# A change to a kernel

A Trainium2 kernel in Tile. Each change is traced through the code before it is run; then its result is given, and at the end why.

## The inputs

From the reference program:

~~~python
kernel_name = 'mk_adaln_d2_jaxref_r8_daa2c0'
~~~

The reference program's inputs, by name, type and shape:

~~~text
L0_attn_hidden_states: float32 [8, 512, 256]
L0_attn_w_qkv: float32 [256, 384]
L0_attn_k_pos: float32 [8, 16, 8]
L0_attn_v_pos: float32 [8, 16, 8]
L0_attn_k_cw1: float32 [128, 128]
L0_attn_k_cb1: float32 [128]
L0_attn_k_cw2: float32 [128, 8]
L0_attn_k_cb2: float32 [8]
L0_attn_v_cw1: float32 [128, 128]
L0_attn_v_cb1: float32 [128]
L0_attn_v_cw2: float32 [128, 8]
L0_attn_v_cb2: float32 [8]
L0_attn_mem_ck: float32 [8, 1, 8]
L0_attn_mem_cv: float32 [8, 1, 8]
L0_attn_w_gate: float32 [256, 96]
L0_attn_b_gate: float32 [96]
L0_attn_w_out: float32 [256, 256]
L0_ffn_gate_weight: float32 [32, 128, 256]
L0_ffn_up_weight: float32 [32, 128, 256]
L0_ffn_down_weight: float32 [32, 256, 128]
L0_ffn_topk_idx: int32 [2048, 4]
L0_ffn_topk_weight: float32 [2048, 4]
L0_c: float32 [8, 256]
L0_wmod: float32 [256, 1536]
L1_attn_c_attn_w: float32 [256, 768]
L1_attn_c_attn_b: float32 [768]
L1_attn_c_proj_w: float32 [256, 256]
L1_attn_c_proj_b: float32 [256]
L1_attn_cam_gate: float32 [128]
L1_attn_cam_w0: float32 [1]
L1_attn_cam_w1: float32 [1]
L1_ffn_ln_w: float32 [256]
L1_ffn_ff_ln_w: float32 [256]
L1_ffn_wq: float32 [256, 2048]
L1_ffn_wk: float32 [256, 512]
L1_ffn_wv: float32 [256, 512]
L1_ffn_wo: float32 [2048, 256]
L1_ffn_wg: float32 [256, 16]
L1_ffn_w1: float32 [16, 256, 256]
L1_ffn_w3: float32 [16, 256, 256]
L1_ffn_w2: float32 [16, 256, 256]
L1_c: float32 [8, 256]
L1_wmod: float32 [256, 1536]
~~~

## The kernel

This version passes the check below. Parts that the changes do not touch are left out, as marked.

~~~python
from contextlib import ExitStack
import numpy as np
import concourse.bass as bass
import concourse.tile as tile
from concourse import mybir
from concourse.masks import make_identity
from concourse._compat import with_exitstack
F32 = mybir.dt.float32
I32 = mybir.dt.int32
BF16 = mybir.dt.bfloat16
U32 = mybir.dt.uint32
AF = mybir.ActivationFunctionType
ALU = mybir.AluOpType
AX = mybir.AxisListType
PSUM = bass.MemoryType.PSUM
P = 128
B, S, D = 8, 512, 256
NT = S // P
NEG = -1.0e30
BIG = 3.0e38
EPS = 1e-5
H0, KV0, G0, DH0 = 32, 8, 4, 8
BLK = 16
NBLK = S // BLK
WIN = 64
# ... lines 26 to 32 left out
GROUPS = [range(0, B - 2), range(B - 2, B)]
R1 = [len(g) * NT * K1 + E1 for g in GROUPS]
def shape_constants():
# ... lines 36 to 49 left out
    same = p[:, None] // BLK == p[None, :] // BLK
# ... lines 51 to 54 left out
    masks.append(np.where(ok, 0.0, NEG))
    masks.append(np.where(ok & ((p[:, None] >= 64) | (p[None, :] >= 64)), 0.0, NEG))
    c["masks"] = np.stack(masks, axis=1)
    beta = np.arange(12)[None, :] - p[:, None] // BLK
# ... lines 59 to 73 left out
def laid_out(x):
# ... lines 75 to 85 left out
    a["pos"] = np.tile(np.concatenate(pos, axis=1), (P // BLK, 1))
    a["cw1"] = np.stack([np.tile(x[f"L0_attn_{n}_cw1"].reshape(BLK, DH0, P), (P // BLK, 1, 1)) for n in "kv"], axis=1)
    a["cb1"] = np.stack([x[f"L0_attn_{n}_cb1"] for n in "kv"], axis=1)
    a["kcw2"] = np.tile(x["L0_attn_k_cw2"], (1, 16))
    a["kcb2"] = np.tile(x["L0_attn_k_cb2"], 16)[:, None]
    a["vcw2"] = np.tile(x["L0_attn_v_cw2"], (1, G0))
    a["vcb2"] = np.tile(x["L0_attn_v_cb2"], G0)[None, :]
# ... lines 93 to 98 left out
    def chunks(m):
        return m.reshape(m.shape[0], 2, P, m.shape[2]).transpose(0, 2, 1, 3).reshape(m.shape[0], P, -1)
# ... lines 101 to 116 left out
    a["wo2"] = x["L1_ffn_wo"].reshape(2, 2, 2, 4, DH2, D).transpose(0, 3, 1, 2, 4, 5).reshape(2048, D)
    w1, w3, w2 = (chunks(x[f"L1_ffn_{n}"]).reshape(E1, P, 2, D) for n in ("w1", "w3", "w2"))
    a["we1"] = np.concatenate([np.stack([w1, w3], axis=3).reshape(E1, P, 4 * D), w2.reshape(E1, P, 2 * D)], axis=2)
    return {k: np.ascontiguousarray(v) for k, v in a.items()}
@with_exitstack
def program(ctx: ExitStack, tc: tile.TileContext, a: dict, out: bass.AP):
    nc = tc.nc
    turn = [0]
    def evac(o, i, pattern="VA"):
        turn[0] += 1
        if pattern[turn[0] % len(pattern)] == "V":
            nc.vector.tensor_copy(o, i)
        else:
            nc.scalar.copy(o, i)
    def load(pool, name, src=None, shape=None):
        src = a[name] if src is None else src
        t = pool.tile(list(shape or src.shape), src.dtype, name=name, tag=name)
        nc.sync.dma_start(t, src)
        return t
    def load_k(pool, name, queue=None):
        src = a[name]
        t = pool.tile([P, src.shape[0] // P, src.shape[1]], F32, name=name, tag=name)
        (queue or nc.sync).dma_start(t, src.rearrange("(k p) m -> p k m", p=P))
        return t
    def load_rows(pool, name):
        n = a[name].shape[1]
        t = pool.tile([P, n], F32, name=name, tag=name)
        nc.sync.dma_start(t, a[name].to_broadcast([P, n]))
        return t
    keep = ctx.enter_context(tc.tile_pool(name="keep", bufs=1))
    dp = ctx.enter_context(tc.tile_pool(name="dram", bufs=1, space=bass.MemoryType.DRAM))
    spill = [dp.tile([P, NT, D], F32, name=f"spill{b}", tag=f"spill{b}") for b in range(B)]
    spill2 = [dp.tile([P, NT, D], F32, name=f"spill2{b}", tag=f"spill2{b}") for b in range(B)]
    xs, ex = [], {}
    ident = keep.tile([P, P], F32, name="ident", tag="ident")
    make_identity(nc, ident)
    mhalf = keep.tile([P, NT], F32, name="mhalf", tag="mhalf")
# ... lines 154 to 156 left out
    none = keep.tile([P, 1], F32, name="none", tag="none")
    nc.gpsimd.memset(none, 0.0)
    ones_b = keep.tile([P, P], BF16, name="ones_b", tag="ones_b")
    nc.gpsimd.memset(ones_b, 1.0)
    lowtri_b = keep.tile([P, P], BF16, name="lowtri_b", tag="lowtri_b")
    nc.gpsimd.memset(lowtri_b, 1.0)
    nc.gpsimd.affine_select(lowtri_b, lowtri_b, pattern=[[-1, P]], compare_op=ALU.is_ge, fill=0.0, base=0, channel_multiplier=1)
    rows1 = [[dp.tile([n * P, D], F32, name=f"rows1_{w}{g}", tag=f"rows1_{w}{g}") for w in "xy"] for g, n in enumerate(R1)]
    for (xd, _), n in zip(rows1, R1):
# ... lines 166 to 169 left out
    with tc.tile_pool(name="modw", bufs=2) as mw, tc.tile_pool(name="modp", bufs=2, space=PSUM) as mp:
        for n in ("L0", "L1"):
            cT = mw.tile([P, 2, B], F32, name="cT", tag="cT")
            nc.sync.dma_start(cT, a[f"{n}_cT"].rearrange("(k p) b -> p k b", p=P))
            wm = mw.tile([P, 2, 6 * D], F32, name="wm", tag="wm")
            nc.sync.dma_start(wm, a[f"{n}_wmod"].rearrange("(k p) m -> p k m", p=P))
            sc = mw.tile([P, 2, B], F32, name="sc", tag="sc")
            nc.scalar.activation(sc, cT, AF.Silu)
            mt = keep.tile([P, 12, B], F32, name=f"modt_{n}", tag=f"modt_{n}")
            pt = mp.tile([P, 12, B], F32, name="pmt", tag="pmt")
# ... lines 180 to 185 left out
            mr = mw.tile([B, 6 * D], F32, name="modr", tag="modr")
            for j in range(3):
                pr = mp.tile([B, 512], F32, name="pmr", tag="pmr")
# ... lines 189 to 193 left out
            for j in (2, 5):
                v = mr[:, j * D:(j + 1) * D]
                sg = mw.tile([B, D], F32, name="sg", tag="sg")
                nc.vector.tensor_scalar(sg, v, 0.0, 2.0, ALU.is_ge, ALU.mult)
                ab = mw.tile([B, D], F32, name="ab", tag="ab")
                nc.vector.scalar_tensor_tensor(ab, v, -1.0, v, ALU.mult, ALU.max)
                nc.vector.tensor_scalar(ab, ab, 0.25, None, ALU.max)
                nc.vector.scalar_tensor_tensor(v, sg, -1.0, ab, ALU.add, ALU.mult)
            mod_t.append(mt)
            md = dp.tile([B, 6 * D], F32, name=f"modr_{n}", tag=f"modr_{n}")
            nc.sync.dma_start(md, mr)
            mod_r.append(md)
    def mod_rows(layer, b, first, n, pool, name):
        t = pool.tile([P, n * D], F32, name=name, tag=name)
        nc.sync.dma_start(t, mod_r[layer][b:b + 1, first * D:(first + n) * D].to_broadcast([P, n * D]))
        return t
    def rsqrt(pool, v, name):
        r = pool.tile([P, NT], F32, name=name, tag=name)
        nc.gpsimd.tensor_scalar(r, v, EPS, None, ALU.add)
        nc.gpsimd.tensor_tensor(r, r, mhalf, ALU.pow)
        return r
    def layer_norm(pool, xb):
        st = pool.tile([P, NT, 6], F32, name="ln_st", tag="ln_st")
        mv = pool.tile([P, NT, 2], F32, name="ln_mv", tag="ln_mv")
        for i in range(NT):
            nc.vector.bn_stats(st[:, i, :], xb[:, i, :])
            nc.vector.bn_aggr(mv[:, i, :], st[:, i, :])
        r = rsqrt(pool, mv[:, :, 1], "ln_r")
        xn = pool.tile([P, NT, D], F32, name="xn", tag="xn")
        for i in range(NT):
            nc.vector.tensor_scalar(xn[:, i, :], xb[:, i, :], mv[:, i, 0:1], r[:, i:i + 1], ALU.subtract, ALU.mult)
        return xn
    def features_first(xn, hT, psum, scale, shift=None):
        for k in range(2):
            pt = psum.tile([P, 512], F32, name="pT", tag="T")
            for i in range(NT):
                nc.tensor.transpose(pt[:, i * P:(i + 1) * P], xn[:, i, k * P:(k + 1) * P], ident)
            if shift is None:
                nc.vector.tensor_scalar(hT[:, k, :], pt, scale[k], None, ALU.mult)
            else:
                nc.vector.tensor_scalar(hT[:, k, :], pt, scale[k], shift[k], ALU.mult, ALU.add)
    def modulated(layer, half, b):
        mt, j = mod_t[layer], 6 * half
        return [mt[:, j + 2 + k, b:b + 1] for k in range(2)], [mt[:, j + k, b:b + 1] for k in range(2)]
    def attention0():
        with ExitStack() as cx:
            cp = cx.enter_context(tc.tile_pool(name="a0c", bufs=1))
            pS = cx.enter_context(tc.tile_pool(name="a0S", bufs=7, space=PSUM))
            pO = cx.enter_context(tc.tile_pool(name="a0O", bufs=1, space=PSUM))
# ... lines 243 to 248 left out
            nsin0 = cp.tile([P, NT, 4], F32, name="nsin0", tag="nsin0")
            nc.vector.tensor_scalar(nsin0, sin0, -1.0, None, ALU.mult)
            m1000 = cp.tile([P, 1], F32, name="m1000", tag="m1000")
            nc.gpsimd.memset(m1000, -1000.0)
            mb = cp.tile([P, 5, P], BF16, name="mb", tag="mb")
            idb = cp.tile([P, P], BF16, name="idb", tag="idb")
            nc.vector.tensor_copy(idb, ident)
            OWN, OLD, OLD0, WM, WM0 = range(5)
            NX = 5
            XA = [cp.tile([P, 2, G0, 4, 32], F32, name=f"XA{n}", tag=f"XA{n}") for n in range(NX)]
            XB = cp.tile([P, 2, G0, 4, 32], F32, name="XB", tag="XB")
            for t in XA + [XB]:
                nc.gpsimd.memset(t, 0.0)
            XK = [cp.tile([P, 2, 2, 4, 32], F32, name=f"XK{n}", tag=f"XK{n}") for n in range(2)]
            with tc.tile_pool(name="a0t", bufs=1) as tp:
# ... lines 264 to 267 left out
            KT = [cp.tile([P, 2, 2, 64 + S], F32, name=f"KT{n}", tag=f"KT{n}") for n in range(2)]
            V0 = [cp.tile([P, NT, 8, 48], F32, name=f"V0{n}", tag=f"V0{n}") for n in range(2)]
            V1 = [cp.tile([P, NT, 8, 32], F32, name=f"V1{n}", tag=f"V1{n}") for n in range(2)]
            VC = [cp.tile([P, 2, 4, 32], F32, name=f"VC{n}", tag=f"VC{n}") for n in range(2)]
# ... lines 272 to 278 left out
            wk = cx.enter_context(tc.tile_pool(name="a0w", bufs=2))
            wk1 = cx.enter_context(tc.tile_pool(name="a0w1", bufs=1))
            pp = cx.enter_context(tc.tile_pool(name="a0p", bufs=8))
            def bank(name):
                return pS.tile([P, 512], F32, name=name, tag="S")
            def rows(hq, w=32):
                return slice(32 * hq, 32 * hq + w)
            state = {}
            def prologue(b):
                st = state[b] = {}
                xb = st["x"] = wk.tile([P, NT, D], F32, name="xb", tag="xb")
                nc.sync.dma_start(xb, a["x"][b].rearrange("(i p) d -> p i d", p=P))
                xn = layer_norm(wk1, xb)
                hT = wk1.tile([P, 2, S], F32, name="hT", tag="hT")
                for k in range(2):
                    pt = bank("pT")
                    for i in range(NT):
                        nc.tensor.transpose(pt[:, i * P:(i + 1) * P], xn[:, i, k * P:(k + 1) * P], ident)
                    scale, shift = modulated(0, 0, b)
                    nc.vector.tensor_scalar(hT[:, k, :], pt, scale[k], shift[k], ALU.mult, ALU.add)
                st["ga"] = mod_rows(0, b, 2, 1, wk, "ga")
                yield
                qs = st["qs"] = wk1.tile([P, 2, S], F32, name="qs", tag="qs")
                for c in range(2):
                    pq = bank("pq")
                    for k in range(2):
                        nc.tensor.matmul(pq, wtok[:, k, c * P:(c + 1) * P], hT[:, k, :], start=k == 0, stop=k == 1)
                    nc.scalar.activation(qs[:, c, :], pq, AF.Copy, scale=SC0)
                yield
                kt, v0, v1 = KT[b % 2], V0[b % 2], V1[b % 2]
                kvp = wk1.tile([P, NT, P], F32, name="kvp", tag="kvp")
                gt = st["gt"] = wk.tile([P, NT, 2, 16, 3], F32, name="gt", tag="gt")
                for i in range(NT):
                    pk = bank("pk")
                    for k in range(2):
                        nc.tensor.matmul(pk[:, :480], hT[:, k, i * P:(i + 1) * P], wtok[:, k, :], start=k == 0, stop=k == 1)
                    r1 = wk.tile([P, 40, 4, 2], F32, name="r1", tag="r1")
                    r2 = wk.tile([P, 40, 4, 2], F32, name="r2", tag="r2")
# ... lines 317 to 344 left out
                for w in range(2):
                    xk = wk1.tile([P, NT, DH0, KV0, 8], F32, name="xk", tag="xk")
# ... lines 347 to 359 left out
                    hw = wk1.tile([P, KV0, NBLK], F32, name="hid", tag=f"hid{w}")
# ... lines 361 to 364 left out
                    )
                    hid.append(hw)
                    yield
                bc = st["bc"] = wk1.tile([P, 2, 16, NBLK], F32, name="bc", tag="bc")
# ... lines 369 to 371 left out
                ckr = wk1.tile([P, 2, 4, NBLK], F32, name="ckr", tag="ckr")
# ... lines 373 to 383 left out
                cv = wk1.tile([P, 2, 4, DH0], F32, name="cv", tag="cv")
# ... lines 385 to 391 left out
            def choose(b, i):
# ... lines 393 to 398 left out
                def turned(x, name, bufs, act=True):
                    o = wk.tile([P, 2, G0, P], F32, name=name, tag=name, bufs=bufs)
                    for hh in range(2):
                        pt = bank("pt")
                        for g in range(G0):
                            nc.tensor.transpose(pt[:, g * P:(g + 1) * P], x[:, hh, g].rearrange("p q s -> p (q s)"), ident)
                        nc.scalar.copy(o[:, hh].rearrange("p g t -> p (g t)"), pt)
                    return o
                qT = turned(xa, "qT", 2)
                sc = wk1.tile([P, 2, G0, 4, NBLK], F32, name="sc", tag="sc")
# ... lines 409 to 416 left out
                mx = wk.tile([P, H0], F32, name="mx", tag="mx")
                nc.vector.tensor_reduce(mx, scn, AX.X, ALU.max)
                imp = wk1.tile([P, KV0, NBLK], F32, name="imp", tag="imp")
# ... lines 420 to 427 left out
                im = wk.tile([P, KV0], F32, name="im", tag="im")
                nc.vector.tensor_reduce(im, imp, AX.X, ALU.max)
                nc.vector.tensor_scalar(im, im, 0.25, -1000.0, ALU.mult, ALU.max)
                ie = wk1.tile([P, KV0, NBLK], F32, name="ie", tag="ie")
                nc.vector.scalar_tensor_tensor(ie, imp, 0.25, im.unsqueeze(2).to_broadcast([P, KV0, NBLK]), ALU.mult, ALU.subtract)
                nc.scalar.activation(ie, ie, AF.Exp)
                thr = wk.tile([P, KV0], F32, name="thr", tag="thr")
# ... lines 435 to 439 left out
                if i:
                    m8 = wk.tile([P, KV0, 8], F32, name="m8", tag="m8")
                    top = wk1.tile([P, KV0, NBLK], F32, name="top", tag="top")
# ... lines 443 to 447 left out
                rep = wk1.tile([P, KV0, nb], F32, name="rep", tag="rep")
# ... lines 449 to 453 left out
                bm = wk1.tile([P, 2, G0, 4, nb], F32, name="bm", tag="bm")
                old = wk.tile([P, 2, G0, 4], F32, name="old", tag="old")
# ... lines 456 to 490 left out
                bw = wk1.tile([P, H0, nw], F32, name="bw", tag="bw")
                nc.gpsimd.tensor_tensor(bw, bmn[:, :, nb - nw:], band[:, 12 - nw:].unsqueeze(1).to_broadcast([P, H0, nw]), ALU.add)
                mw = wk.tile([P, H0], F32, name="mw", tag="mw")
# ... lines 494 to 501 left out
                mfn = wk.tile([P, 2, G0, 4], F32, name="mfn", tag="mfn")
                nc.vector.tensor_reduce(mfn.rearrange("p a g q -> p (a g q)"), bmn, AX.X, ALU.max)
                xs_ = [xa]
                if i >= 2:
                    xb = XB
                    nc.gpsimd.tensor_copy(xb.rearrange("p a g q s -> p (a g q) s")[:, :, :DH0], xa.rearrange("p a g q s -> p (a g q) s")[:, :, :DH0])
                    xs_.append(xb)
                for t, x in enumerate(xs_):
                    m = min(16, nb - 16 * t)
# ... lines 511 to 517 left out
            def attend(b, i):
# ... lines 519 to 522 left out
                ao = wk.tile([P, 2, 16, DH0], F32, name="ao", tag="ao")
                pending = []
                def epilogue(hh, po):
                    so = wk1.tile([P, G0, P], F32, name="so", tag="so")
                    nc.scalar.copy(so.rearrange("p g t -> p (g t)"), po)
                    pt = bank("pto")
                    for g in range(G0):
                        nc.tensor.transpose(pt[:, g * P:(g + 1) * P], so[:, g, :], ident)
                    o = pt.rearrange("p (n s) -> p n s", s=32)[:, :, :27].rearrange("p n (r e) -> p n r e", r=3)
                    rs = wk.tile([P, 16, 3], F32, name="rs", tag="rs")
                    nc.vector.reciprocal(rs, o[:, :, :, 8])
                    nc.vector.tensor_tensor(rs, rs, st["gt"][:, i, hh], ALU.mult)
                    tm = wk.tile([P, 16, 3, DH0], F32, name="tm", tag="tm")
# ... lines 536 to 538 left out
                    if hh:
# ... lines 540 to 543 left out
                        aT = wk.tile([P, 2, P], F32, name="aT", tag="aT")
# ... lines 545 to 548 left out
                        ty = wk.tile([P, D], F32, name="ty", tag="ty")
                        nc.vector.tensor_tensor(ty, py[:, :D], st["ga"], ALU.mult)
                        nc.gpsimd.tensor_tensor(st["x"][:, i, :], st["x"][:, i, :], ty, ALU.add)
                        nc.sync.dma_start(spill[b][:, i, :], st["x"][:, i, :])
                def values(hh, j, pe, po):
                    if j is None:
                        nc.tensor.matmul(po, vc[:, hh].rearrange("p q s -> p (q s)"), ecT[:, hh].rearrange("p g t -> p (g t)"), start=True, stop=False, skip_group_check=True)
                        return
                    for hq in range(4):
                        h = 4 * hh + hq
                        if j >= 0:
                            nc.tensor.matmul(po[rows(hq), :], v0[:, j, h, 9:41], pe[hq], start=False, stop=False, skip_group_check=True)
                        else:
                            for w in range(2):
                                v = v0[:, i, h, :32] if w else v1[:, i, h, :]
                                nc.tensor.matmul(
                                    po[rows(hq), :].rearrange("p (g w t) -> p w g t", g=G0, w=2)[:, w], v, pe[hq][:, w * 256:(w + 1) * 256].rearrange("p (g t) -> p g t", g=G0),
                                    start=False, stop=w == 1, skip_group_check=True)
                def flush():
                    while pending:
                        f, *args = pending.pop(0)
                        f(*args)
                for hh in range(2):
                    po = None
                    for j in list(range(i + 1)) + [-1]:
                        ps = [bank("pf") for _ in range(4)]
# ... lines 575 to 597 left out
                        for hq in range(4):
                            e = pp.tile([P, 512], F32, name="e", tag="e")
                            nc.scalar.activation(e, ps[hq], AF.Exp, scale=SC0)
                            pe.append(e)
                        flush()
                        if po is None:
                            po = pO.tile([P, 512], F32, name="po", tag="O")
                            pending.append((values, hh, None, None, po))
                        pending.append((values, hh, j, pe, po))
                        yield
                    pending.append((epilogue, hh, po))
                flush()
                yield
            def interleave(*gens):
                gens = [g for g in gens if g is not None]
                while gens:
                    for g in list(gens):
                        if next(g, StopIteration) is StopIteration:
                            gens.remove(g)
            interleave(prologue(0))
            interleave(choose(0, 0))
            pro = None
            for b in range(B):
                for i in range(NT):
                    nxt = choose(b, i + 1) if i + 1 < NT else choose(b + 1, 0) if b + 1 < B else None
                    interleave(attend(b, i), nxt, prologue(b + 1) if i == 2 and b + 1 < B else None)
    def ffn0():
        with ExitStack() as cx:
            cp = cx.enter_context(tc.tile_pool(name="f0c", bufs=1))
            wk = cx.enter_context(tc.tile_pool(name="f0w", bufs=2))
            wp = cx.enter_context(tc.tile_pool(name="f0e", bufs=3))
            pg = cx.enter_context(tc.tile_pool(name="f0g", bufs=2, space=PSUM))
            po = cx.enter_context(tc.tile_pool(name="f0o", bufs=2, space=PSUM))
            pT = cx.enter_context(tc.tile_pool(name="f0T", bufs=2, space=PSUM))
            nt = B0 * NT
            ti = cp.tile([P, nt, K0], I32, name="ti", tag="ti")
            nc.sync.dma_start(ti, a["tki"].rearrange("(n p) k -> p n k", p=P))
            tw = cp.tile([P, nt, K0], F32, name="tw", tag="tw")
            nc.sync.dma_start(tw, a["tkw"].rearrange("(n p) k -> p n k", p=P))
            tf = cp.tile([P, nt, K0], F32, name="tf", tag="tf")
            nc.vector.tensor_copy(tf, ti)
            wexp = cp.tile([P, nt, E0], F32, name="wexp", tag="wexp")
            full = [P, nt, E0]
            for k in range(K0):
                dst = wexp if k == 0 else wk.tile(full, F32, name="wtmp", tag="wtmp")
# ... lines 643 to 647 left out
            for b in range(B0):
                xn = layer_norm(wk, xs[b])
                hT = cp.tile([P, 2, S], F32, name=f"f0h{b}", tag=f"f0h{b}")
                features_first(xn, hT, pT, *modulated(0, 1, b))
                hTs.append(hT)
                ys.append(cp.tile([P, NT, D], F32, name=f"f0y{b}", tag=f"f0y{b}"))
            for e in range(E0):
                we = wp.tile([P, 768], F32, name="we", tag="we")
                nc.sync.dma_start(we, a["we0"][e])
                for b in range(B0):
                    g = pg.tile([P, 512], F32, name="g", tag="g")
                    u = pg.tile([P, 512], F32, name="u", tag="u")
# ... lines 660 to 662 left out
                    sg = wk.tile([P, S], F32, name="sg", tag="sg", bufs=3)
                    nc.scalar.activation(sg, g, AF.Silu)
                    nc.vector.tensor_tensor(sg, sg, u, ALU.mult)
                    for i in range(NT):
                        if i % 2 == 0:
                            o = po.tile([P, 2, D], F32, name="o", tag="o")
                        nc.tensor.matmul(o[:, i % 2, :], sg[:, i * P:(i + 1) * P], we[:, 512:768], start=True, stop=True)
                        w = wexp[:, b * NT + i, e:e + 1]
                        y = ys[b][:, i, :]
# ... lines 672 to 680 left out
    def attention1():
        with ExitStack() as cx:
            cp = cx.enter_context(tc.tile_pool(name="a1c", bufs=1))
            wk = cx.enter_context(tc.tile_pool(name="a1w", bufs=2))
            hp = cx.enter_context(tc.tile_pool(name="a1h", bufs=3))
            pmm = cx.enter_context(tc.tile_pool(name="a1mm", bufs=3, space=PSUM))
            pS = cx.enter_context(tc.tile_pool(name="a1S", bufs=2, space=PSUM))
            pT = cx.enter_context(tc.tile_pool(name="a1T", bufs=3, space=PSUM))
# ... lines 689 to 691 left out
            lw = cp.tile([P, 1], F32, name="lw", tag="lw")
# ... lines 693 to 697 left out
            def probabilities(lhs, rhs, dst):
                for i in range(NT):
                    ti = slice(i * P, (i + 1) * P)
                    ps = pS.tile([P, 512], F32, name="ps", tag="S")
                    for k, (l, r) in enumerate(zip(lhs, rhs)):
                        nc.tensor.matmul(ps, l[:, ti], r, start=k == 0, stop=k == len(lhs) - 1)
                    nm = hp.tile([P, 2], F32, name="nm", tag="nm")
                    nc.vector.tensor_reduce(nm[:, 0:1], ps, AX.X, ALU.max, negate=True)
                    nc.vector.tensor_scalar(nm[:, 0:1], nm[:, 0:1], SC1, None, ALU.mult)
                    pr = hp.tile([P, S], F32, name="pr", tag="pr")
# ... lines 708 to 710 left out
                    pt = pT.tile([P, 512], F32, name="pt", tag="T")
# ... lines 712 to 714 left out
            for b in range(B):
                xb = xs[b]
                xn = layer_norm(wk, xb)
                hT = wk.tile([P, 2, S], F32, name="hT", tag="hT")
                features_first(xn, hT, pT, *modulated(1, 0, b))
                ga = mod_rows(1, b, 2, 1, wk, "ga")
                qk = wk.tile([P, 4, S], F32, name="qk", tag="qk")
                for c in range(4):
                    pq = pmm.tile([P, 512], F32, name="pq", tag="mm")
                    for k in range(2):
                        nc.tensor.matmul(pq, caw[:, k, c * P:(c + 1) * P], hT[:, k, :], start=k == 0, stop=k == 1)
                    nc.scalar.activation(qk[:, c, :], pq, AF.Identity, bias=cab[:, c:c + 1])
                vt = wk.tile([P, NT, D], F32, name="vt", tag="vt")
                for i in range(NT):
                    pv = pmm.tile([P, 512], F32, name="pv", tag="mm")
                    for k in range(2):
                        nc.tensor.matmul(pv[:, :D], hT[:, k, i * P:(i + 1) * P], caw[:, k, 512:768], start=k == 0, stop=k == 1)
                    nc.vector.tensor_tensor(vt[:, i, :], pv[:, :D], cabv, ALU.add)
                prT = wk.tile([P, NT, S], F32, name="prT", tag="prT")
                probabilities([qk[:, 0, :]], [qk[:, 2, :]], prT)
                px = pmm.tile([P, 512], F32, name="px", tag="mm")
                for j in range(NT):
                    nc.tensor.matmul(px, vt[:, j, :P], prT[:, j, :], start=j == 0, stop=j == NT - 1)
                th = wk.tile([P, S], F32, name="th", tag="th")
                nc.scalar.activation(th, px, AF.Tanh, scale=camg)
                nc.vector.scalar_tensor_tensor(th, th, lw, qk[:, 0, :], ALU.mult, ALU.add)
                prT = wk.tile([P, NT, S], F32, name="prT", tag="prT")
                probabilities([th, qk[:, 1, :]], [qk[:, 2, :], qk[:, 3, :]], prT)
                cT = wk.tile([P, 2, S], F32, name="cT", tag="cT")
                for k in range(2):
                    px = pmm.tile([P, 512], F32, name="px", tag="mm")
# ... lines 746 to 748 left out
                for i in range(NT):
                    py = pmm.tile([P, 512], F32, name="py", tag="mm")
                    for k in range(2):
                        nc.tensor.matmul(py[:, :D], cT[:, k, i * P:(i + 1) * P], cpw[:, k, :], start=k == 0, stop=k == 1)
                    ty = wk.tile([P, D], F32, name="ty", tag="ty")
# ... lines 754 to 756 left out
    def mean_square(pool, src, name):
        ms = pool.tile([P, NT], F32, name=name, tag=name)
        for i in range(NT):
            sq = pool.tile([P, D], F32, name="sq", tag="sq")
            nc.vector.tensor_tensor_reduce(
                out=sq, in0=src[:, i, :], in1=src[:, i, :], scale=1.0 / D, scalar=0.0,
                op0=ALU.mult, op1=ALU.add, accum_out=ms[:, i:i + 1],
            )
        return ms
    def rms_norm(pool, src, bufs=None):
        r = rsqrt(pool, mean_square(pool, src, "rms_m"), "rms_r")
        xn = pool.tile([P, NT, D], F32, name="xn", tag="xn", bufs=bufs)
        for i in range(NT):
            nc.vector.tensor_scalar(xn[:, i, :], src[:, i, :], r[:, i:i + 1], None, ALU.mult)
        return xn
    def attention2():
        with ExitStack() as cx:
            cp = cx.enter_context(tc.tile_pool(name="a2c", bufs=1))
            wk = cx.enter_context(tc.tile_pool(name="a2w", bufs=1))
            w2 = cx.enter_context(tc.tile_pool(name="a2v", bufs=2))
            pS = cx.enter_context(tc.tile_pool(name="a2S", bufs=3, space=PSUM))
            pT = cx.enter_context(tc.tile_pool(name="a2T", bufs=2, space=PSUM))
            pav = cx.enter_context(tc.tile_pool(name="a2av", bufs=2, space=PSUM))
            pmm = cx.enter_context(tc.tile_pool(name="a2mm", bufs=1, space=PSUM))
            wk2, wv2, wq2, wo2 = (load_k(cp, n) for n in ("wk2", "wv2", "wq2", "wo2"))
            cos2, sin2, caus = (load(cp, n) for n in ("cos2", "sin2", "caus"))
            VT = [cp.tile([P, NT, 4, 3, DH2], F32, name=f"VT{n}", tag=f"VT{n}") for n in range(2)]
# ... lines 784 to 786 left out
            def rotated(w, col, hT, dst):
                tc_ = w2.tile([P, 2, S], F32, name="tc", tag="tc")
                ts_ = w2.tile([P, 2, S], F32, name="ts", tag="ts", bufs=1)
                for c in range(2):
                    pq = pmm.tile([P, 512], F32, name="pq", tag="mm")
                    for k in range(2):
                        nc.tensor.matmul(pq, w[:, k, col + c * P:col + (c + 1) * P], hT[:, k, :], start=k == 0, stop=k == 1)
                    nc.vector.tensor_tensor(tc_[:, c, :], pq, cos2, ALU.mult)
                    nc.vector.tensor_tensor(ts_[:, c, :], pq, sin2, ALU.mult)
# ... lines 796 to 802 left out
            def prologue(b):
                st = state[b] = {}
                h1 = xs[b]
                nc.sync.dma_start(spill[b], h1)
                xn = layer_norm(wk, h1)
                mr = mod_rows(1, b, 3, 2, wk, "mr")
                nc.gpsimd.tensor_tensor(h1, xn, mr[:, D:].unsqueeze(1).to_broadcast([P, NT, D]), ALU.mult)
                nc.gpsimd.tensor_tensor(h1, h1, mr[:, :D].unsqueeze(1).to_broadcast([P, NT, D]), ALU.add)
                yield
                hn = rms_norm(wk, h1)
                hT = st["hT"] = w2.tile([P, 2, S], F32, name="hT", tag="hT")
                features_first(hn, hT, pT, [lnw[:, 0, k:k + 1] for k in range(2)])
                yield
                st["k"] = []
                yield from keys(b, 0)
                yield from queries(b, 0)
                vt = VT[b % 2]
                for i in range(NT):
                    pv = pmm.tile([P, 512], F32, name="pv", tag="mm")
                    for k in range(2):
                        nc.tensor.matmul(pv, hT[:, k, i * P:(i + 1) * P], wv2[:, k, :], start=k == 0, stop=k == 1)
                    nc.scalar.copy(vt[:, i, :, 0:3:2, :], pv.rearrange("p (a h d) -> p a h d", a=4, h=2))
                    yield
            def keys(b, s):
                kT = w2.tile([P, 2, S], F32, name="kT", tag="kT")
                rotated(wk2, 256 * s, state[b]["hT"], kT)
                state[b]["k"].append(kT)
                yield
            def queries(b, sg):
                qT = state[b]["q", sg] = w2.tile([P, 2, S], F32, name="qT", tag="qT")
                rotated(wq2, sg * 256, state[b]["hT"], qT)
                yield
            def scores(b, sg, pr, i, PT):
                qT, kT = state[b]["q", sg], state[b]["k"][sg // 4]
                n = P * (i + 1)
                ps = [pS.tile([P, 512], F32, name="ps", tag="S") for _ in range(2)]
# ... lines 839 to 842 left out
                nm = w2.tile([P, 2], F32, name="nm", tag="nm", bufs=4)
                for h in range(2):
                    lf = w2.tile([P, S], F32, name="lf", tag="lf", bufs=5)
# ... lines 846 to 849 left out
                    nc.scalar.activation(lf[:, :n], lf[:, :n], AF.Exp, scale=-1.0, bias=nm[:, h:h + 1])
                    lfs.append(lf)
                return lfs
            def turn(i, lfs, PT):
                ti = slice(i * P, (i + 1) * P)
                for h in range(2):
                    pt = pT.tile([P, 512], F32, name="pt", tag="T")
                    for j in range(i + 1):
                        nc.tensor.transpose(pt[:, j * P:(j + 1) * P], lfs[h][:, j * P:(j + 1) * P], ident)
                    evac(PT[h][:, :i + 1, ti], pt[:, :P * (i + 1)].rearrange("p (j q) -> p j q", j=i + 1), "A")
            def values(b, sg, pr, h, PT, half, po):
                v = VT[b % 2][:, :, 2 * (sg // 4) + pr, h:h + 2, :].rearrange("p j o d -> p j (o d)")
                for j in (2 * half, 2 * half + 1):
                    nc.tensor.matmul(po[:, j * P:], v[:, j], PT[h][:, j, j * P:], start=j == 0, stop=j == NT - 1)
            def divide(h, po, oT):
                rows, other = (slice(64 * h, 64 * h + 64), slice(64 - 64 * h, 128 - 64 * h))
                sm = w2.tile([P, S], F32, name="sm", tag="sm", bufs=1)
                nc.vector.reciprocal(sm[rows, :], po[other, :])
                nc.vector.tensor_tensor(oT[rows, :], po[rows, :], sm[rows, :], ALU.mult)
            def output(b, sg, oTs):
                for i in range(0, NT, 2):
                    py = pmm.tile([P, 2, D], F32, name="py", tag="mm")
                    for u in range(2):
                        for c in range(4):
                            nc.tensor.matmul(py[:, u, :], oTs[c][:, (i + u) * P:(i + u + 1) * P], wo2[:, 2 * (sg - 1) + c, :], start=c == 0, stop=c == 3)
                    nc.vector.tensor_tensor(xs[b][:, i:i + 2, :], xs[b][:, i:i + 2, :], py, ALU.add)
                    yield
            for _ in prologue(0):
                pass
            def pair(name):
                return w2.tile([P, NT, S], F32, name=name, tag="PT", bufs=4).rearrange("p n t -> p (n t)")
            def after(b):
                yield from gating(b, wk, w2.tile([P, 2, S], F32, name="hf", tag="ts", bufs=1), (pT, "T"), (pmm, "mm"))
                for gi, g in enumerate(GROUPS):
                    if b == g[-1]:
                        yield from by_expert(gi, wk, pair, (pmm, "mm"))
            last, oTs, side, ready = None, [], [], None
            for b in range(B):
                for sg in range(8):
                    if sg < 7:
                        side.insert(0, queries(b, sg + 1))
                    if sg == 2:
                        side.insert(0, keys(b, 1))
                    if sg == 4 and b + 1 < B:
                        side.append(prologue(b + 1))
                    for pr in range(2):
                        PT = [w2.tile([P, NT, S], F32, name="PT", tag="PT", bufs=4) for _ in range(2)]
                        for i in range(NT):
                            lfs = scores(b, sg, pr, i, PT)
                            if last:
                                lb, lsg, lpr, lPT = last
                                h, half = i // 2, i % 2
                                if i == 0:
                                    oT = w2.tile([P, S], F32, name="oT", tag="oT", bufs=5)
                                    oTs.append(oT)
                                if half == 0:
                                    po = pav.tile([P, 512], F32, name="po", tag="av")
                                values(lb, lsg, lpr, h, lPT, half, po)
                                if half:
                                    divide(h, po, oT)
                                if i == 3 and lpr == 1 and lsg % 2:
                                    side.append(output(lb, lsg, oTs))
                                    oTs = []
                                    if lsg == 7:
                                        side.append(after(lb))
                            if side and next(side[0], StopIteration) is StopIteration:
                                side.pop(0)
                            if ready:
                                turn(*ready)
                            ready = (i, lfs, PT)
                        turn(*ready)
                        ready = None
                        last = (b, sg, pr, PT)
                    while side and (sg == 7 or len(side) > 2):
                        if next(side[0], StopIteration) is StopIteration:
                            side.pop(0)
            lb, lsg, lpr, lPT = last
            oT = w2.tile([P, S], F32, name="oT", tag="oT", bufs=5)
            for h in range(2):
                po = pav.tile([P, 512], F32, name="po", tag="av")
                for half in range(2):
                    values(lb, lsg, lpr, h, lPT, half, po)
                divide(h, po, oT)
            for _ in output(lb, lsg, oTs + [oT]):
                pass
    def gating(b, pool, hT, psT, psm):
        x2 = xs[b]
        nc.scalar.dma_start(spill2[b], x2)
        yield
        r = rsqrt(pool, mean_square(pool, x2, "rms_m"), "rms_r")
        yield
        for i in range(NT):
            nc.vector.scalar_tensor_tensor(x2[:, i, :], x2[:, i, :], r[:, i:i + 1], ex["lnw"], ALU.mult, ALU.mult)
        yield
        for k in range(2):
            pt = psT[0].tile([P, 512], F32, name="pT", tag=psT[1])
            for i in range(NT):
                nc.tensor.transpose(pt[:, i * P:(i + 1) * P], x2[:, i, k * P:(k + 1) * P], ident)
            nc.scalar.copy(hT[:, k, :], pt)
            yield
        pl = psm[0].tile([P, 512], F32, name="pl", tag=psm[1])
        for i in range(NT):
            for k in range(2):
                nc.tensor.matmul(pl[:, i * E1:(i + 1) * E1], hT[:, k, i * P:(i + 1) * P], ex["wg"][:, k, :], start=k == 0, stop=k == 1)
        lg = pool.tile([P, NT, E1], F32, name="lg", tag="lg")
        nc.vector.tensor_copy(lg, pl[:, :NT * E1].rearrange("p (i e) -> p i e", i=NT))
        m8 = pool.tile([P, NT, 8], F32, name="m8", tag="m8")
        i8 = pool.tile([P, NT, 8], U32, name="i8", tag="i8")
        for i in range(NT):
            nc.vector.max(m8[:, i, :], lg[:, i, :])
            nc.vector.max_index(i8[:, i, :], m8[:, i, :], lg[:, i, :])
        for gi, g in enumerate(GROUPS):
            if b in g:
                n0 = (b - g[0]) * NT
                nc.vector.tensor_copy(ex["fi"][gi][:, n0:n0 + NT, :], i8[:, :, :K1])
        gs = ex["gates"][:, b * NT:(b + 1) * NT, :]
        nc.vector.tensor_tensor(gs, m8[:, :, :K1], m8[:, :, 0:1].to_broadcast([P, NT, K1]), ALU.subtract)
        nc.scalar.activation(gs, gs, AF.Exp)
        yield
        gr = pool.tile([P, NT], F32, name="gr", tag="gr")
        nc.vector.tensor_reduce(gr, gs, AX.X, ALU.add)
        nc.vector.reciprocal(gr, gr)
        nc.vector.tensor_tensor(gs, gs, gr.unsqueeze(2).to_broadcast([P, NT, K1]), ALU.mult)
        yield
    def by_expert(gi, pool, big, psm):
        g, fi, pu, ne = GROUPS[gi], ex["fi"][gi], ex["pu"][gi], E1
        nt = len(g) * NT
        ng = K1 * nt
        c = ne * ng
# ... lines 979 to 987 left out
        for o in range(0, c, 512):
            m = min(512, c - o)
            pr = psm[0].tile([P, 512], F32, name="pr", tag=psm[1])
# ... lines 991 to 994 left out
        end = pool.tile([P, 4, ne], F32, name="end", tag="end")
        ci = pool.tile([P, ne], I32, name="ci", tag="ci")
        nc.vector.tensor_copy(end[:, 0, :], cum.rearrange("p (e g) -> p e g", e=ne)[:, :, ng - 1])
        for o in range(0, c, 512):
            m = min(512, c - o)
            pq = psm[0].tile([P, 512], F32, name="pq", tag=psm[1])
# ... lines 1001 to 1013 left out
        cmp = pool.tile([P, ne], F32, name="cmp", tag="cmp")
        te = pool.tile([P, 1], F32, name="te", tag="te")
# ... lines 1016 to 1018 left out
        pt = psm[0].tile([P, 512], F32, name="pte", tag=psm[1])
# ... lines 1020 to 1043 left out
    def experts1():
        with ExitStack() as cx:
            cp = cx.enter_context(tc.tile_pool(name="f1c", bufs=1))
            rp = cx.enter_context(tc.tile_pool(name="f1r", bufs=4))
            pg = cx.enter_context(tc.tile_pool(name="f1g", bufs=3, space=PSUM))
            po = cx.enter_context(tc.tile_pool(name="f1o", bufs=2, space=PSUM))
            pT = cx.enter_context(tc.tile_pool(name="f1T", bufs=3, space=PSUM))
            hf = cp.tile([P, 2, S], F32, name="hf", tag="hf")
            last = gating(B - 1, cp, hf, (pT, "T"), (po, "o"))
            next(last)
            wall = cp.tile([P, E1, 6 * D], F32, name="wall", tag="wall")
            for e in range(E1):
                nc.sync.dma_start(wall[:, e, :], a["we1"][e])
            for _ in last:
                pass
            ng = len(GROUPS[-1]) * NT * K1 * E1
            for _ in by_expert(len(GROUPS) - 1, cp, lambda n: cp.tile([P, ng], F32, name=n, tag=n), (po, "o")):
                pass
            st = {}
            def tokens(gi, t):
                xt = rp.tile([P, D], F32, name="xt", tag="xt", bufs=6)
                nc.sync.dma_start(xt, rows1[gi][0][t * P:(t + 1) * P, :])
                pt = pT.tile([P, 2, P], F32, name="pt", tag="T")
                for k in range(2):
                    nc.tensor.transpose(pt[:, k, :], xt[:, k * P:(k + 1) * P], ident)
                xT = st["x", gi, t] = rp.tile([P, 2, P], F32, name="xT", tag="xT")
                nc.vector.tensor_copy(xT, pt)
            def hidden(gi, t):
                e = st["e", gi, t] = nc.values_load(
                    ex["ti"][0:1, gi, t:t + 1], engines=(mybir.EngineType.PE,), min_val=0, max_val=E1 - 1,
                    skip_runtime_bounds_check_because="the experts are clipped to the last one")
                xT = st.pop(("x", gi, t))
                g = pg.tile([P, 512], F32, name="g", tag="g")
                for k in range(2):
                    nc.tensor.matmul(g, xT[:, k, :], wall[:, bass.ds(e, 1), k * 2 * D:(k + 1) * 2 * D], start=k == 0, stop=k == 1)
                sg = st["s", gi, t] = rp.tile([P, D], F32, name="sg", tag="sg")
                nc.scalar.activation(sg, g[:, :D], AF.Silu)
                nc.vector.tensor_tensor(sg, sg, g[:, D:], ALU.mult)
            def turned(gi, t):
                sg = st.pop(("s", gi, t))
                pt = pT.tile([P, 2, P], F32, name="pt", tag="T")
                for k in range(2):
                    nc.tensor.transpose(pt[:, k, :], sg[:, k * P:(k + 1) * P], ident)
                sT = st["t", gi, t] = rp.tile([P, 2, P], F32, name="sT", tag="sT")
                nc.scalar.copy(sT, pt)
            def outputs(gi, t):
                e, sT = st.pop(("e", gi, t)), st.pop(("t", gi, t))
                o = po.tile([P, 512], F32, name="o", tag="o")
                for k in range(2):
                    nc.tensor.matmul(o[:, :D], sT[:, k, :], wall[:, bass.ds(e, 1), (4 + k) * D:(5 + k) * D], start=k == 0, stop=k == 1)
                y = rp.tile([P, D], F32, name="y", tag="y")
                nc.scalar.copy(y, o[:, :D])
                nc.sync.dma_start(rows1[gi][1][t * P:(t + 1) * P, :], y)
            def combine(gi):
                g = GROUPS[gi]
                nt = len(g) * NT
                queue = []
                def add(acc, yk, b, i, k, last):
                    nc.vector.scalar_tensor_tensor(acc[:, i, :], yk, ex["gates"][:, b * NT + i, k:k + 1], acc[:, i, :], ALU.mult, ALU.add)
                    if last:
                        gb, xr = last
                        nc.vector.tensor_tensor(acc, acc, gb.unsqueeze(1).to_broadcast([P, NT, D]), ALU.mult)
                        nc.vector.tensor_tensor(acc, acc, xr, ALU.add)
                        nc.sync.dma_start(out[b].rearrange("(i p) d -> p i d", p=P), acc)
                for b in g:
                    gb = mod_rows(1, b, 5, 1, rp, "gb")
                    xr = rp.tile([P, NT, D], F32, name="xr", tag="xr", bufs=2)
                    acc = rp.tile([P, NT, D], F32, name="acc", tag="acc", bufs=2)
                    nc.scalar.dma_start(xr, spill[b])
                    nc.scalar.dma_start(acc, spill2[b])
                    for i in range(NT):
                        for k in range(K1):
                            q = k * nt + (b - g[0]) * NT + i
                            yk = rp.tile([P, D], F32, name="yk", tag="yk", bufs=14)
                            nc.gpsimd.indirect_dma_start(
                                out=yk, out_offset=None, in_=rows1[gi][1][:, :], in_offset=bass.IndirectOffsetOnAxis(ap=ex["pu"][gi][:, q:q + 1], axis=0))
                            queue.append((acc, yk, b, i, k, (gb, xr) if i == NT - 1 and k == K1 - 1 else None))
                            if len(queue) > 10:
                                add(*queue.pop(0))
                            yield
                for q in queue:
                    add(*q)
            order = [(gi, t) for gi in range(len(GROUPS)) for t in range(R1[gi])]
            rest = None
            with tc.manual_schedule(engines={mybir.EngineType.PE}):
                for n in range(-2, len(order) + 2):
                    if 0 <= n + 2 < len(order):
                        tokens(*order[n + 2])
                    if 0 <= n < len(order):
                        hidden(*order[n])
                    if 0 <= n - 1 < len(order):
                        turned(*order[n - 1])
                    if 0 <= n - 2 < len(order):
# ... lines 1137 to 1139 left out
                        elif rest:
                            for _ in range(2 + n % 2):
                                next(rest, None)
                for _ in rest:
                    pass
# ... lines 1145 to 1148 left out
    xp = ctx.enter_context(tc.tile_pool(name="xs", bufs=1))
    for b in range(B):
        xs.append(xp.tile([P, NT, D], F32, name=f"x{b}", tag=f"x{b}"))
        nc.scalar.dma_start(xs[b], spill[b])
    ex["wg"], ex["lnw"] = load_k(xp, "wg2"), load_rows(xp, "lnwr")
    ex["gates"] = xp.tile([P, B * NT, K1], F32, name="gates", tag="gates")
    ex["fi"] = [xp.tile([P, len(g) * NT, K1], F32, name=f"fi{n}", tag=f"fi{n}") for n, g in enumerate(GROUPS)]
    ex["pu"] = [xp.tile([P, len(g) * NT * K1], U32, name=f"pu{n}", tag=f"pu{n}") for n, g in enumerate(GROUPS)]
    ex["ti"] = xp.tile([1, len(GROUPS), P], I32, name="ti", tag="ti")
# ... lines 1158 to 1161 left out
def build(arrays):
    import concourse.bacc as bacc
    nc = bacc.Bacc("TRN2", target_bir_lowering=False, num_devices=1)
    aps = {
        name: nc.dram_tensor(f"in_{name}", v.shape, mybir.dt.from_np(v.dtype), kind="ExternalInput").ap()
        for name, v in arrays.items()
    }
    out = nc.dram_tensor("out_0", (B, S, D), F32, kind="ExternalOutput").ap()
    with tile.TileContext(nc) as tc:
        program(tc, aps, out)
    return nc
def kernel(**inputs):
    from concourse.bass_utils import run_bass_kernel_spmd as run
    arrays = {**laid_out({k: np.asarray(v) for k, v in inputs.items()}), **shape_constants()}
    nc = build(arrays)
    r = run(nc, [{f"in_{k}": v for k, v in arrays.items()}], core_ids=[0])
    return r.results[0]["out_0"]
~~~

## The check

Each version is built for the chip and then run in the instruction-level simulator with its race detector on. The run must end, and the outputs must be finite and agree with the reference within bounds. A version can fail by a data race, a semaphore race, a deadlock, NaN or inf, wrong values, a read of memory that it has not written, or a refusal by the build. The simulator fills memory that was never written with NaN and refuses most reads of bytes that still belong to an earlier tile. Tile gives a tile its slot at its first write; tiles of one tag take their slots in the order in which the code first writes them, while other ready work may be reordered; a deadlock over slots is found when the kernel is built. The race detector takes semaphore waits and drains, with what follows from them, as order. Queue order serves between TensorE's matmuls and transposes, except in the row-tile case below; on another engine it does not order a compute instruction's write after an earlier compute instruction's read, whatever the distance. It also counts as data races, when nothing orders them, two engines on one PSUM bank and 32-partition quadrant, reads included; two matmuls from different row tiles of one tiling mode into one bank and quadrant; and two Pool instructions in which different Q7 cores both read or both write the same 16 partitions, the cores being counted from each operand's start partition. A wait on an engine's compute instruction covers its earlier compute instructions. Most reads of SBUF or PSUM bytes last written under another tensor's name are refused, padding included.

## Change 1, to the kernel above

~~~diff
--- before.py
+++ after.py
@@ -883,7 +883,7 @@
                 for gi, g in enumerate(GROUPS):
                     if b == g[-1]:
                         yield from by_expert(gi, wk, pair, (pmm, "mm"))
-            last, oTs, side, ready = None, [], [], None
+            last, oTs, side, slow, ready = None, [], [], [], None
             for b in range(B):
                 for sg in range(8):
                     if sg < 7:
@@ -911,9 +911,10 @@
                                     side.append(output(lb, lsg, oTs))
                                     oTs = []
                                     if lsg == 7:
-                                        side.append(after(lb))
-                            if side and next(side[0], StopIteration) is StopIteration:
-                                side.pop(0)
+                                        slow.append(after(lb))
+                            for todo in [side or slow] + [slow] * (i % 2):
+                                if todo and next(todo[0], StopIteration) is StopIteration:
+                                    todo.pop(0)
                             if ready:
                                 turn(*ready)
                             ready = (i, lfs, PT)
@@ -923,6 +924,9 @@
                     while side and (sg == 7 or len(side) > 2):
                         if next(side[0], StopIteration) is StopIteration:
                             side.pop(0)
+            while slow:
+                if next(slow[0], StopIteration) is StopIteration:
+                    slow.pop(0)
             lb, lsg, lpr, lPT = last
             oT = w2.tile([P, S], F32, name="oT", tag="oT", bufs=5)
             for h in range(2):
@@ -1114,11 +1118,11 @@
                     for i in range(NT):
                         for k in range(K1):
                             q = k * nt + (b - g[0]) * NT + i
-                            yk = rp.tile([P, D], F32, name="yk", tag="yk", bufs=14)
+                            yk = rp.tile([P, D], F32, name="yk", tag="yk", bufs=18)
                             nc.gpsimd.indirect_dma_start(
                                 out=yk, out_offset=None, in_=rows1[gi][1][:, :], in_offset=bass.IndirectOffsetOnAxis(ap=ex["pu"][gi][:, q:q + 1], axis=0))
                             queue.append((acc, yk, b, i, k, (gb, xr) if i == NT - 1 and k == K1 - 1 else None))
-                            if len(queue) > 10:
+                            if len(queue) > 14:
                                 add(*queue.pop(0))
                             yield
                 for q in queue:
@@ -1138,7 +1142,7 @@
                         if order[n - 2] == (0, R1[0] - 1):
                             rest = combine(0)
                         elif rest:
-                            for _ in range(2 + n % 2):
+                            for _ in range(2):
                                 next(rest, None)
                 for _ in rest:
                     pass
~~~

### Trace

1. The hunks in order.
 - Hunk 1: a new Python list `slow` beside `side`. No memory.
 - Hunk 2: `after(lb)` goes to `slow`. Each trip steps `side or slow`, and `slow` once more when `i` is odd. This moves the gating work: `spill2[b]`, `xs[b]`, tile `hf` (pool `w2`, tag "ts", bufs=1), PSUM tags "T" and "mm".
 - Hunk 3: `slow` is drained after the `b` loop and before the last `output`.
 - Hunk 4: `yk` gets 18 slots instead of 14, and the queue limit goes from 10 to 14.
 - Hunk 5: `combine(0)` is advanced 2 steps a turn instead of 2 or 3.

2. The steps of `after(lb)`, by the yields of `gating`:
 - s1: `nc.scalar.dma_start(spill2[b], x2)`
 - s2: `rsqrt(...)`
 - s3: the in-place scaling of `x2`
 - s4: transposes and `nc.scalar.copy(hT[:, k, :], pt)` for k=0
 - s5: the same for k=1
 - s6: `pl` with the matmuls that read `hT[:, k, i * P:(i + 1) * P]`, then top-8 and exp
 - s7: the sum and the division

 Here `hT` is `w2.tile([P, 2, S], F32, name="hf", tag="ts", bufs=1)`. Its life runs from s4 to s6.

3. First arrival in the loop. At b=0, sg=7 the `while side and (sg == 7 ...)` loop empties `side`. At b=1, sg=0 the list becomes [queries(1,1)] and `last` is (0,7,1).
 - pr=0, i=0: `side` steps queries(1,1), which runs `rotated` and yields.
 - i=1: queries(1,1) stops and is popped. `slow` is empty, and the guard `if todo and` holds.
 - i=2: both lists are empty.
 - i=3: `lpr == 1 and lsg % 2` is true, so `output(0,7)` goes to `side` and `after(0)` to `slow`. The todo list is [side, slow]: `output` adds chunks 0 and 1, then `after` runs s1.

4. Does s1 read a finished `xs[0]`? `output` handles `i` in 0, 2 with a yield between. Only its first trip has been written when s1 copies all of `x2` to `spill2[0]`. The second trip's `nc.vector.tensor_tensor(xs[b][:, i:i + 2, :], ...)` with i=2 comes at pr=1, i=0. Dependencies follow the order of the code, so the DMA is kept ahead of that add. `spill2[0]` chunks 2 and 3 then lack the contribution of sg 6 and 7. `combine` loads that buffer as `acc`. This is a finite wrong value and no race. In the old code the FIFO `side` finished `output` before `after`.

5. Continuing at b=1, sg=0, pr=1:
 - i=0: [side], `output` second trip.
 - i=1: [side, slow], `output` stops and is popped, then s2.
 - i=2: `side` is empty, so `slow` runs s3.
 - i=3: `side or slow` is `slow`, and `[slow] * 1` adds it again. s4 and s5 both run, so `hf` is fully written.

 Then sg=1 starts with `side.insert(0, queries(b, sg + 1))`, which is queries(1,2).
 - pr=0, i=0: [side], so queries(1,2) runs `rotated`.
 - i=1: queries stops, then `slow` runs s6.

 One `rotated` call therefore falls between the write of `hf` and its read by the `pl` matmuls.

6. What does that `rotated` call need? It takes `ts_ = w2.tile([P, 2, S], ..., tag="ts", bufs=1)`, the same pool and tag as `hf`, with one slot. Its c=0 trip writes `pq = pmm.tile(..., tag="mm")`, then `tensor_tensor(tc_[:, c, :], pq, cos2, ...)`, then `tensor_tensor(ts_[:, c, :], pq, sin2, ...)`. The pool `a2mm` has bufs=1.
 - The first write of `ts_` waits for the release of `hf`, which depends on all of its accessors, the `pl` matmuls included.
 - `pl` is `psm[0].tile(..., tag=psm[1])` with `(pmm, "mm")`, so it needs the only "mm" slot.
 - That slot is held by `pq` until the `ts_` multiply has read it.

 The circle is: `ts_` waits for `hf`, `hf` for `pl`, `pl` for `pq`, and `pq` for the multiply into `ts_`.

7. Could the scheduler escape by letting `pl` go first? Tiles of one tag are first written in code order. In "mm" that order is `pq` (c=0), `pq` (c=1), `pl`. In "ts" it is `hf`, then `ts_`. Neither can swap. Lines 796 to 802 of `rotated` are left out, but the circle closes on printed lines alone. `tc_` has its own tag and cannot break it.

8. Was the old order free of this? There s1 fell at sg=0, pr=1, i=2 and s2 at i=3. At sg=1, queries took i=0 and i=1, s3 fell at i=2 and s4 at i=3. Then s5 and s6 fell at pr=1, i=0 and i=1. No `rotated` lay between s4 and s6, so `hf` was released before the next `ts_`. The new pace moved s4 and s5 ahead of the sg boundary.

9. Hunk 3: `after(7)` is never appended inside the loop, because b=8 does not exist, so the drain covers only earlier batches. `experts1` runs `gating(B - 1, ...)` itself. Nothing further turns on this hunk.

10. Hunk 4: each `combine` trip makes one `yk`, appends it and pops once the length exceeds 14. At most 15 are unread, under 18 slots. The four more tiles cost 4 × 256 × 4 = 4096 bytes a partition. The total over all open pools cannot be formed, since `by_expert` is partly left out.

11. Hunk 5: fewer steps leave more for `for _ in rest: pass`, which drains them before the unseen lines that follow. Only the timing changes.

12. Weighing. Two faults stand. The early `spill2` copy gives wrong values, but only a kernel that runs could show them. The slot circle between tags "ts" and "mm" at b=1, sg=1 depends on no timing and would be met while the kernel is being built, so it ranks first. The forecast is a deadlock found by the build.

Verdict before the run: it deadlocks (chance of passing: 2 in 100).

### Result

The version deadlocked.

~~~text
DeadlockException: Deadlock detected!
Tile ln_mv_29025 (needed by I-29027, InstBNStatsAggregate from kernel.py::220) is waiting for a slot of tag 'ln_mv' (without tag= or offset=, a tile's tag is its name) of pool 'a2w' (bufs=1); all of that tag's slots are held by ln_mv_27004.
Tile mr_29042 (needed by I-29043, InstDMACopy from kernel.py::208) is waiting for a slot of tag 'mr' (without tag= or offset=, a tile's tag is its name) of pool 'a2w' (bufs=1); all of that tag's slots are held by mr_27021.
Tile ln_st_31045 (needed by I-31047, InstBNStats from kernel.py::219) is waiting for a slot of tag 'ln_st' (without tag= or offset=, a tile's tag is its name) of pool 'a2w' (bufs=1); all of that tag's slots are held by ln_st_29024.
Tile pq_24196 (needed by I-24197, InstMatmult from kernel.py::793) is waiting for a slot of tag 'mm' of pool 'a2mm' (bufs=1); all of that tag's slots are held by pq_24191.
Tile ts_24190 (needed by I-24195, InstTensorTensor from kernel.py::795) is waiting for a slot of tag 'ts' (without tag= or offset=, a tile's tag is its name) of pool 'a2v' (bufs=1); all of that tag's slots are held by hf_24010.
Tile xn_27016 (needed by I-27017, InstTensorScalarPtr from kernel.py::224) is waiting for a slot of tag 'xn' (without tag= or offset=, a tile's tag is its name) of pool 'a2w' (bufs=1); all of that tag's slots are held by xn_25040.
If the tiles on a line above must be live at the same time, raise bufs= for their tag or give some of them another tag.
  line 1180, in kernel: nc = build(arrays)
  line 1174, in build: with tile.TileContext(nc) as tc:
~~~

## Trying a fix

Steps 5 and 6 hold: ts_24190 waits for hf_24010, pq_24196 for pq_24191, with the `rotated` call between hf's write and `pl`. Hunk 2's pacing split them; the `k` loop's `yield` allows it. Step 4's early `spill2` copy needs mending too: `after` must follow a finished `output`.

~~~diff
--- before.py
+++ after.py
@@ -875,4 +875,6 @@
                     nc.vector.tensor_tensor(xs[b][:, i:i + 2, :], xs[b][:, i:i + 2, :], py, ALU.add)
                     yield
+                if sg == 7 and b + 1 < B:
+                    slow.append(after(b))
             for _ in prologue(0):
                 pass
@@ -911,6 +913,4 @@
                                     side.append(output(lb, lsg, oTs))
                                     oTs = []
-                                    if lsg == 7:
-                                        slow.append(after(lb))
                             for todo in [side or slow] + [slow] * (i % 2):
                                 if todo and next(todo[0], StopIteration) is StopIteration:
@@ -951,5 +951,4 @@
                 nc.tensor.transpose(pt[:, i * P:(i + 1) * P], x2[:, i, k * P:(k + 1) * P], ident)
             nc.scalar.copy(hT[:, k, :], pt)
-            yield
         pl = psm[0].tile([P, 512], F32, name="pl", tag=psm[1])
         for i in range(NT):
~~~

Both transposes, `hf` and the `pl` matmuls now fall in one step, so no `rotated` can take "ts" or "mm" between them. `output` queues `after` only past its second trip, so `spill2` gets finished rows. No memory is added. The main risk is `by_expert`, partly left out: its "PT" and "mm" tiles meet the main loop at another pace and may close a second circle. A pass is somewhat likelier than not. Chance of passing: 66 in 100.

The patched version passed the check.

The run confirms that the patched version builds, finishes and agrees with the reference. Both mends went in together, so neither is proven alone, and it was not run on a chip. The patch cures the circle. It keeps `slow` and the odd-trip step, and gives up the pauses between the two `hf` writes and `pl`. In `experts1` those pauses did nothing, since one loop drains `gating` there. The worry about `by_expert` was a guess at left-out lines.

## Why change 1 failed

The rule comes from the check's text: a tile takes its slot at its first write, and tiles of one tag are first written in code order. Before the change, the one-step pace of `side` kept every `queries` step out of the gap between the writes of `hf` and `pl`. For the copy, a read placed before a write in the code gets the old bytes.

On a chip. The build stops while the instructions are being ordered, so no program exists and nothing reaches a chip.

The trace in hindsight. Steps 5 and 6 decided it, and they hold.

Recounted: s1 falls at b=1, sg=0, pr=0, i=3. At pr=1, s2 falls at i=1, s3 at i=2, and s4 with s5 at i=3. The old placement in step 8 also recounts, with s6 at sg=1, pr=1, i=1. The 15 unread `yk` tiles and 4096 bytes hold.

The message confirms the "ts" and "mm" waits. The link through `pl` rests on the code. Step 4's early `spill2` copy is right by the code, but no run showed it alone. The patched version lacks it, since `slow.append(after(b))` follows the last add. Lines 796 to 802 of `rotated` were not needed.

To carry over. When a change alters how often or in what order interleaved generators are stepped, list for each tag whose slots can all be held, single-slot tags first, the yields between a tile's first write and its last read, and check which other generator can write that tag, or take a slot the read needs, in that gap.
